# A change to a kernel

A Trainium2 kernel in Tile. Each change is traced through the code before it is run; then its result is given, and at the end why.

## The inputs

From the reference program:

~~~python
kernel_name = 'mk_xattn_ffn_d1_seqx_r2_5da952'
~~~

The reference program's inputs, by name, type and shape:

~~~text
x: float32 [16, 512, 512]
ctx_2048: float32 [16, 512, 1024]
mask_BxS2_if0: int32 [16, 512]
L0_xattn_W_in: float32 [512, 512]
L0_xattn_b_in: float32 [512]
L0_xattn_g_res: float32 [512]
L0_xattn_g_init: float32 [1024]
L0_ffn_W_r: float32 [512, 512]
L0_ffn_W_k: float32 [512, 512]
L0_ffn_W_v: float32 [512, 512]
L0_ffn_mu_r: float32 [512]
L0_ffn_mu_k: float32 [512]
~~~

## The kernel

This version passes the check below.

~~~python
import math
from contextlib import ExitStack
import numpy as np
import concourse.bass as bass
import concourse.tile as tile
from concourse import mybir
from concourse._compat import with_exitstack
F32 = mybir.dt.float32
F32R = mybir.dt.float32r
F16 = mybir.dt.float16
BF16 = mybir.dt.bfloat16
I32 = mybir.dt.int32
AF = mybir.ActivationFunctionType
ALU = mybir.AluOpType
AX = mybir.AxisListType
PSUM = bass.MemoryType.PSUM
DRAM = bass.MemoryType.DRAM
P = 128
ENGINES = ("tensor", "vector", "scalar", "gpsimd", "sync")
T = 512
D = 512
DG = 1024
NJ = 4
NC = 4
EPSILON = 0.001
BCOEF = float(np.exp(np.float32(-EPSILON)))
ADEC = -math.expm1(-EPSILON)
class InOrder:
    def __init__(self, tc):
        for name in ENGINES:
            setattr(self, name, InOrderEngine(tc, getattr(tc.nc, name)))
class InOrderEngine:
    def __init__(self, tc, engine):
        self._tc, self._engine = tc, engine
    def __getattr__(self, name):
        op = getattr(self._engine, name)
        def issue(*args, **kwargs):
            return self._tc.keep_in_program_order(op(*args, **kwargs))
        return issue
@with_exitstack
def block_kernel(
    ctx: ExitStack,
    tc: tile.TileContext,
    x: bass.AP,
    xT: bass.AP,
    cx: bass.AP,
    mask: bass.AP,
    winT: bass.AP,
    brow: bass.AP,
    ginit: bass.AP,
    wrT: bass.AP,
    wkT: bass.AP,
    wvT: bass.AP,
    cols_d: bass.AP,
    consts_d: bass.AP,
    tri_d: bass.AP,
    out: bass.AP,
):
    nc = InOrder(tc)
    NB = x.shape[0]
    cpool = ctx.enter_context(tc.tile_pool(name="cpool", bufs=1))
    wpool = ctx.enter_context(tc.tile_pool(name="wpool", bufs=1))
    xpool = ctx.enter_context(tc.tile_pool(name="xpool", bufs=3))
    rpool = ctx.enter_context(tc.tile_pool(name="rpool", bufs=2))
    apool = ctx.enter_context(tc.tile_pool(name="apool", bufs=4))
    gpool = ctx.enter_context(tc.tile_pool(name="gpool", bufs=5))
    hpool = ctx.enter_context(tc.tile_pool(name="hpool", bufs=4))
    tpool = ctx.enter_context(tc.tile_pool(name="tpool", bufs=2))
    spool = ctx.enter_context(tc.tile_pool(name="spool", bufs=3))
    dpool = ctx.enter_context(tc.tile_pool(name="dpool", bufs=3, space=DRAM))
    ps_mm = ctx.enter_context(tc.tile_pool(name="ps_mm", bufs=3, space=PSUM))
    ps_tr = ctx.enter_context(tc.tile_pool(name="ps_tr", bufs=4, space=PSUM))
    ps_c = ctx.enter_context(tc.tile_pool(name="ps_c", bufs=1, space=PSUM))
    x_of, raw_of, xh_of, mv_of, rs_of, s_of, cx_of, sq_of = ({} for _ in range(8))
    pc_of, pa_of, pk_of, pr_of, pw_of, tr_of, pm_of = ({} for _ in range(7))
    r2_of, y_of, pv_of, m_of, kr_of, ka_of, sg_of = ({} for _ in range(7))
    def load_raw(b):
        raw_of[b] = []
        for h in range(2):
            t = rpool.tile([P, 2, T], F32, tag="raw", name=f"raw{b}_{h}")
            nc.sync.dma_start(
                t, xT[b].rearrange("(p cc) t -> p cc t", cc=NC)[:, 2 * h : 2 * h + 2]
            )
            raw_of[b].append(t)
    def load_x(b):
        t = xpool.tile([P, NJ, D], F32, tag="x", name=f"x{b}")
        nc.sync.dma_start(t, x[b].rearrange("(p j) d -> p j d", j=NJ))
        x_of[b] = t
    def load_ctx(b, j):
        t = gpool.tile([P, DG], F32, tag="cx", name=f"cx{b}_{j}")
        nc.sync.dma_start(t, cx[b].rearrange("(p j) d -> p j d", j=NJ)[:, j])
        cx_of[(b, j)] = t
    tri = cpool.tile([P, P], F16, name="tri")
    ones = cpool.tile([P, P], F16, name="ones")
    consts = cpool.tile([P, 3, P], F32, name="consts")
    iota, scan_m, ident = consts[:, 0], consts[:, 1], consts[:, 2]
    b_bc = cpool.tile([P, D], F32, name="b_bc")
    g_bc = cpool.tile([P, D], F32, name="g_bc")
    cols = cpool.tile([P, 3, NC], F32, name="cols")
    g_c, mu = cols[:, 0], cols[:, 1:3]
    om = cpool.tile([P, 2, NC], F32, name="om")
    msk = cpool.tile([P, NC, NB], I32, name="msk")
    mhalf = cpool.tile([P, NJ], F32, name="mhalf")
    plug = cpool.tile([P, NB, NJ], I32, name="plug")
    wh, wl, wstage = {}, {}, {}
    def load_w(nm, src, tag):
        wstage[nm] = []
        for h in range(2):
            t = hpool.tile([P, 2, D], F32, tag=tag, name=f"ws{nm}{h}")
            for g in range(2):
                nc.sync.dma_start(t[:, g], src[:, 2 * h + g])
            wstage[nm] += [t[:, 0], t[:, 1]]
        wh[nm] = wpool.tile([P, NC, D], F32R, name=f"wh{nm}")
        wl[nm] = wpool.tile([P, NC, D], F32R, name=f"wl{nm}")
    def hi_w(nm, c):
        nc.scalar.copy(wh[nm][:, c], wstage[nm][c])
    def lo_w(nm, c, eng):
        eng.tensor_tensor(
            wl[nm][:, c], wstage[nm][c], wh[nm][:, c].bitcast(F32), ALU.subtract
        )
    def prep_wa_mean():
        gm = tpool.tile([P, NC, P], F32, tag="pv", name="gm")
        nc.vector.tensor_scalar(
            gm, g_c.unsqueeze(2).broadcast_to([P, NC, P]), 1.0 / D, None, ALU.mult
        )
        pm = ps_mm.tile([P, D], F32, tag="mm", name="pm")
        for c in range(NC):
            nc.tensor.matmul(
                pm, gm[:, c], wstage["a"][c], start=(c == 0), stop=(c == NC - 1)
            )
        pm_of["a"] = pm
    def prep_wa(c):
        w = wstage["a"][c]
        nc.vector.scalar_tensor_tensor(
            w, w, g_c[:, c : c + 1], pm_of["a"], ALU.mult, ALU.subtract
        )
        hi_w("a", c)
    hj = cpool.tile([P, 2, NC, NB], F32, name="hj")
    ohj = cpool.tile([P, NC, NB, NJ], F16, name="ohj")
    lh_of, cp_of = [], {}
    def limbs():
        lm = tpool.tile([P, NC, 3, NB], I32, tag="pv", name="lm")
        nc.vector.tensor_scalar(lm[:, :, 0], msk, 2047, None, ALU.bitwise_and)
        nc.vector.tensor_scalar(
            lm[:, :, 1], msk, 11, 2047, ALU.arith_shift_right, ALU.bitwise_and
        )
        nc.vector.tensor_scalar(lm[:, :, 2], msk, 22, None, ALU.arith_shift_right)
        lh = tpool.tile([P, NC, 3, NB], F16, tag="kr", name="lh")
        nc.vector.tensor_copy(lh, lm)
        pc = ps_c.tile([P, NC, 3, NB], F32, tag="c", name="pcum")
        for c in range(NC):
            for k in range(c + 1):
                nc.tensor.matmul(
                    pc[:, c], tri if k == c else ones, lh[:, k], start=(k == 0), stop=(k == c)
                )
        lh_of.append(pc)
    def boundaries():
        pc = lh_of.pop()
        cum = tpool.tile([P, 3, NC, NB], I32, tag="kr", name="cum")
        for w in range(3):
            nc.vector.tensor_copy(cum[:, w], pc[:, :, w])
        for w, sh in ((1, 11), (2, 22)):
            nc.vector.tensor_scalar(cum[:, w], cum[:, w], sh, None, ALU.logical_shift_left)
        neg = tpool.tile([P, NC, NB], I32, tag="sg", name="neg")
        v = cum[:, 0]
        nc.vector.memset(neg, -1)
        for t in (cum[:, 1], cum[:, 2], msk, neg):
            nc.gpsimd.tensor_tensor(v, v, t, ALU.add)
        nc.vector.tensor_scalar(neg, v, 31, T, ALU.arith_shift_right, ALU.bitwise_and)
        nc.gpsimd.tensor_tensor(v, v, neg, ALU.add)
        nc.vector.tensor_scalar(cum[:, 1], v, 2, None, ALU.arith_shift_right)
        nc.vector.tensor_scalar(cum[:, 2], v, 3, None, ALU.bitwise_and)
        nc.vector.tensor_copy(hj, cum[:, 1:3])
        nc.vector.tensor_tensor(
            ohj,
            hj[:, 1].unsqueeze(3).broadcast_to([P, NC, NB, NJ]),
            iota[:, 0:NJ].unsqueeze(1).unsqueeze(1).broadcast_to([P, NC, NB, NJ]),
            ALU.is_equal,
        )
    def make_plug(b0, n, eng):
        cp = ps_c.tile([P, n * (NJ + 1)], F32, tag="c", name=f"cp{b0}")
        cnt = cp[:, : n * NJ].rearrange("p (b j) -> p b j", j=NJ)
        pb = cp[:, n * NJ :]
        for b in range(b0, b0 + n):
            ohp = tpool.tile([P, NC, P], F16, tag="pv", name=f"ohp{b}")
            eng.tensor_tensor(
                ohp,
                hj[:, 0, :, b].unsqueeze(2).broadcast_to([P, NC, P]),
                iota.unsqueeze(1).broadcast_to([P, NC, P]),
                ALU.is_equal,
            )
            for c in range(NC):
                nc.tensor.matmul(
                    cnt[:, b - b0], ohp[:, c], ohj[:, c, b], start=(c == 0), stop=(c == NC - 1)
                )
        cp_of[b0] = cnt, pb
    def end_plug(b0, n):
        cnt, pb = cp_of.pop(b0)
        bm = spool.tile([P, n, NJ], F16, tag="bm", name=f"bm{b0}", bufs=1)
        nc.vector.tensor_scalar(bm, cnt, 1.0, None, ALU.min)
        for j in range(1, NJ):
            nc.vector.tensor_tensor(bm[:, :, j], bm[:, :, j], bm[:, :, j - 1], ALU.add)
        nc.tensor.matmul(pb, tri, bm[:, :, NJ - 1], start=True, stop=True)
        pf = spool.tile([P, n, NJ], F32, tag="pf", name=f"pf{b0}", bufs=1)
        nc.vector.tensor_tensor(pf, bm, pb.unsqueeze(2).broadcast_to([P, n, NJ]), ALU.add)
        nc.vector.tensor_scalar(pf, pf, -1.0, 0.0, ALU.add, ALU.max)
        nc.vector.tensor_copy(plug[:, b0 : b0 + n], pf)
    def x_hi(b, c, tag="xh"):
        pool = apool if tag == "xh" else hpool
        t = pool.tile([P, 2, T], F32R, tag=tag, name=f"xh{b}_{c}")
        nc.scalar.copy(t[:, 0], raw_of[b][c // 2][:, c % 2])
        xh_of[b, c] = t
    def x_lo(b, c, eng):
        t = xh_of[b, c]
        eng.tensor_tensor(
            t[:, 1], raw_of[b][c // 2][:, c % 2], t[:, 0].bitcast(F32), ALU.subtract
        )
    def stat1(b, j):
        if j == 0:
            mv_of[b] = (
                spool.tile([P, NJ, 6], F32, tag="st", name=f"st{b}"),
                spool.tile([P, NJ, 2], F32, tag="mv", name=f"mv{b}"),
            )
        st, mv = mv_of[b]
        nc.vector.bn_stats(st[:, j], x_of[b][:, j])
        nc.vector.bn_aggr(mv[:, j], st[:, j])
    def stat1_act(b):
        sm = spool.tile([P, NJ, 2], F32, tag="st", name=f"sm{b}")
        mv_of[b] = sm, spool.tile([P, NJ, 2], F32, tag="mv", name=f"mv{b}")
        for j in range(NJ):
            jk = tpool.tile([P, D], BF16, tag="junk", name=f"jm{b}_{j}", bufs=1)
            nc.scalar.activation(jk, x_of[b][:, j], AF.Copy, accum_out=sm[:, j, 0:1])
        nc.vector.tensor_scalar(sm[:, :, 1], sm[:, :, 0], -1.0 / D, None, ALU.mult)
        for j in range(NJ):
            jk = tpool.tile([P, D], BF16, tag="junk", name=f"jv{b}_{j}", bufs=1)
            nc.scalar.activation(
                jk, x_of[b][:, j], AF.Square, bias=sm[:, j, 1:2], accum_out=sm[:, j, 0:1]
            )
        nc.vector.tensor_scalar(mv_of[b][1][:, :, 1], sm[:, :, 0], 1.0 / D, None, ALU.mult)
    def stat1_end(b, dma=True):
        _, mv = mv_of.pop(b)
        rs = spool.tile([P, NJ], F32, tag="rs", name=f"rs{b}")
        nc.vector.tensor_scalar(rs, mv[:, :, 1], 1.0 + 1e-5, 1e-10, ALU.mult, ALU.add)
        nc.gpsimd.tensor_tensor(rs, rs, mhalf, ALU.pow)
        rs_of[b] = rs
        if dma:
            nc.gpsimd.dma_start(
                x_of[b], b_bc.unsqueeze(1).broadcast_to([P, NJ, D]), accum_op=ALU.add
            )
    def add_b(b, j, eng):
        eng.tensor_tensor(x_of[b][:, j], x_of[b][:, j], b_bc, ALU.add)
    def sq(b, j):
        if j == 0:
            sq_of[b] = spool.tile([P, NJ], F32, tag="sq", name=f"sq{b}")
        jk = tpool.tile([P, DG], BF16, tag="junk", name=f"jk{b}_{j}", bufs=1)
        nc.scalar.activation(jk, cx_of[b, j], AF.Square, accum_out=sq_of[b][:, j : j + 1])
    def sq_end(b):
        nc.vector.tensor_scalar(sq_of[b], sq_of[b], 1.0 / DG, 1e-5, ALU.mult, ALU.add)
        nc.gpsimd.tensor_tensor(sq_of[b], sq_of[b], mhalf, ALU.pow)
    def scan_u(b, j):
        u = cx_of[b, j][:, :D]
        nc.vector.scalar_tensor_tensor(
            u, u, sq_of[b][:, j : j + 1], g_bc, ALU.mult, ALU.mult
        )
    def scan_u2(b, j):
        u = cx_of[b, j][:, :D]
        nc.scalar.activation(u, u, AF.Copy, scale=sq_of[b][:, j : j + 1])
        nc.gpsimd.tensor_tensor(u, u, g_bc, ALU.mult)
    def scan_c(b, j):
        u = cx_of[b, j][:, :D]
        nc.vector.scalar_tensor_tensor(
            u, cx_of[b, j - 1][:, :D], ADEC, u, ALU.mult, ALU.add
        )
    def scan_mm(b):
        pc = ps_c.tile([P, D], F32, tag="c", name=f"pc{b}")
        nc.tensor.matmul(pc, scan_m, cx_of[b, NJ - 1][:, :D], start=True, stop=True)
        pc_of[b] = pc
        s_of[b] = dpool.tile([T, D], F32, tag="dr", name=f"dr{b}")
    def scan_s(b, j):
        u = cx_of[b, j][:, :D]
        nc.vector.scalar_tensor_tensor(u, pc_of[b], ADEC ** (j + 1), u, ALU.mult, ALU.add)
        nc.sync.dma_start(s_of[b].rearrange("(p j) d -> p j d", j=NJ)[:, j], u)
    def mm3(ps, lh, rh):
        n = 0
        for q, w in ((0, 0), (0, 1), (1, 0)):
            for c in range(NC):
                nc.tensor.matmul(
                    ps, lh(c, q, w), rh(c, q, w), start=(n == 0), stop=(n == 3 * NC - 1)
                )
                n += 1
    W2 = lambda nm, w: (wh, wl)[w][nm]
    def a_mm(b, j, pool=None):
        pool, tag = pool or (ps_mm, "mm")
        ps = pool.tile([P, D], F32, tag=tag, name=f"pa{b}_{j}")
        sl = slice(j * P, (j + 1) * P)
        mm3(ps, lambda c, q, w: xh_of[b, c][:, q, sl], lambda c, q, w: W2("a", w)[:, c])
        pa_of[b, j] = ps
    def a_mm4(b, banks):
        pss = []
        for j, (pool, tag) in enumerate(banks):
            pa_of[b, j] = pool.tile([P, D], F32, tag=tag, name=f"pa{b}_{j}")
            pss.append(pa_of[b, j])
        for n, (q, w) in enumerate(((0, 0), (0, 1), (1, 0))):
            for j in range(NJ):
                for c in range(NC):
                    nc.tensor.matmul(
                        pss[j],
                        xh_of[b, c][:, q, j * P : (j + 1) * P],
                        W2("a", w)[:, c],
                        start=(n == 0 and c == 0),
                        stop=(n == 2 and c == NC - 1),
                    )
    def a_end(b, j):
        xt = x_of[b][:, j]
        nc.vector.scalar_tensor_tensor(
            xt, pa_of.pop((b, j)), rs_of[b][:, j : j + 1], xt, ALU.mult, ALU.add
        )
    def gather(b, j):
        nc.gpsimd.indirect_dma_start(
            out=x_of[b][:, j],
            out_offset=None,
            in_=s_of[b],
            in_offset=bass.IndirectOffsetOnAxis(ap=plug[:, b, j : j + 1], axis=0),
            compute_op=ALU.add,
        )
    def stat2(b, j):
        st = spool.tile([P, 6], F32, tag="st2", name=f"st2{b}_{j}", bufs=4)
        mv = spool.tile([P, 2], F32, tag="mv2", name=f"mv2{b}_{j}", bufs=4)
        r = spool.tile([P, 2], F32, tag="r2", name=f"r2{b}_{j}", bufs=4)
        nc.vector.bn_stats(st, x_of[b][:, j])
        nc.vector.bn_aggr(mv, st)
        nc.vector.tensor_scalar(r[:, 0:1], mv[:, 1:2], 1e-5, None, ALU.add)
        nc.gpsimd.tensor_tensor(r[:, 0:1], r[:, 0:1], mhalf[:, 0:1], ALU.pow)
        r2_of[b, j] = (mv, r)
    def bias2(b, j):
        mv, r = r2_of[b, j]
        nc.vector.scalar_tensor_tensor(
            r[:, 1:2], mv[:, 0:1], -1.0, r[:, 0:1], ALU.mult, ALU.mult
        )
    def norm2(b, j):
        mv, r = r2_of.pop((b, j))
        y = tpool.tile([P, D], F32, tag="y", name=f"y{b}_{j}")
        nc.scalar.activation(
            y, x_of[b][:, j], AF.Identity, scale=r[:, 0:1], bias=r[:, 1:2]
        )
        y_of[b, j] = y
    def transp(b, j):
        if j == 0:
            tr_of[b] = [
                ps_tr.tile([P, T], F32, tag="tr", name=f"tr{b}_{c}") for c in range(NC)
            ]
        y = y_of.pop((b, j))
        for c in range(NC):
            nc.tensor.transpose(
                tr_of[b][c][:, j * P : (j + 1) * P], y[:, c * P : (c + 1) * P], ident
            )
    def mix_prev(b, w, c):
        pt, o = tr_of[b][c], om[:, w, c : c + 1]
        pv = tpool.tile([P, T], F32, tag="pv", name=f"pv{b}_{w}_{c}")
        nc.vector.memset(pv[:, 0:1], 0.0)
        nc.scalar.activation(pv[:, P:], pt[:, : T - P], AF.Copy, scale=o)
        nc.scalar.activation(pv[:, 1:P], pt[:, T - P : T - 1], AF.Copy, scale=o)
        pv_of[b, w, c] = pv
    def mix(b, w, c):
        pv = pv_of[b, w, c]
        nc.vector.scalar_tensor_tensor(
            pv, tr_of[b][c], mu[:, w, c : c + 1], pv, ALU.mult, ALU.add
        )
    def mix_hi(b, w, c):
        pv = pv_of[b, w, c]
        t = hpool.tile([P, 2, T], F32R, tag=f"m{w}", name=f"m{b}_{w}_{c}")
        nc.scalar.copy(t[:, 0], pv)
        m_of[b, w, c] = t
    def mix_lo(b, w, c):
        t = m_of[b, w, c]
        nc.vector.tensor_tensor(
            t[:, 1], pv_of.pop((b, w, c)), t[:, 0].bitcast(F32), ALU.subtract
        )
    def k_mm(b, d):
        ps = ps_mm.tile([P, T], F32, tag="mm", name=f"pk{b}_{d}")
        sl = slice(d * P, (d + 1) * P)
        mm3(ps, lambda c, q, w: W2("k", w)[:, c, sl], lambda c, q, w: m_of[b, 1, c][:, q])
        pk_of[b, d] = ps
    def k_relu(b, d):
        kr = tpool.tile([P, T], F32, tag="kr", name=f"kr{b}_{d}")
        nc.scalar.activation(kr, pk_of[b, d], AF.Relu)
        kr_of[b, d] = kr
    def k_sq(b, d):
        kr = kr_of[b, d]
        nc.vector.scalar_tensor_tensor(kr, pk_of.pop((b, d)), 0.0, kr, ALU.max, ALU.mult)
    def k_hi(b, d):
        kr = kr_of[b, d]
        t = hpool.tile([P, 2, T], F32R, tag="ka", name=f"ka{b}_{d}")
        nc.scalar.copy(t[:, 0], kr)
        ka_of[b, d] = t
    def k_lo(b, d, eng):
        t = ka_of[b, d]
        eng.tensor_tensor(t[:, 1], kr_of.pop((b, d)), t[:, 0].bitcast(F32), ALU.subtract)
    def r_mm(b, j):
        ps = ps_mm.tile([P, D], F32, tag="mm", name=f"pr{b}_{j}")
        sl = slice(j * P, (j + 1) * P)
        mm3(ps, lambda c, q, w: m_of[b, 0, c][:, q, sl], lambda c, q, w: W2("r", w)[:, c])
        pr_of[b, j] = ps
    def r_sig(b, j):
        sg = tpool.tile([P, D], F32, tag="sg", name=f"sg{b}_{j}")
        nc.scalar.activation(sg, pr_of.pop((b, j)), AF.Sigmoid)
        sg_of[b, j] = sg
    def v_mm(b, j):
        ps = ps_mm.tile([P, D], F32, tag="mm", name=f"pw{b}_{j}")
        sl = slice(j * P, (j + 1) * P)
        mm3(ps, lambda c, q, w: ka_of[b, c][:, q, sl], lambda c, q, w: W2("v", w)[:, c])
        pw_of[b, j] = ps
    def v_end(b, j):
        sg = sg_of.pop((b, j))
        nc.vector.tensor_tensor(sg, pw_of.pop((b, j)), sg, ALU.mult)
        nc.gpsimd.tensor_tensor(x_of[b][:, j], x_of[b][:, j], sg, ALU.add)
    def store(b, j0, j1):
        nc.sync.dma_start(
            out[b].rearrange("(p j) d -> p j d", j=NJ)[:, j0:j1], x_of[b][:, j0:j1]
        )
    def heat(n):
        ps = ps_tr.tile([P, D], F32, tag="tr", name=f"heat{n}")
        for _ in range(n):
            nc.tensor.matmul(ps, ones, hot, start=True, stop=True)
    DVE, POOL = nc.vector, nc.gpsimd
    nc.vector.memset(mhalf, -0.5)
    nc.vector.memset(ones, 1.0)
    hot = tpool.tile([P, D], F16, tag="y", name="hot")
    nc.vector.memset(hot, 0.0)
    warm = spool.tile([P, NJ], F32, tag="sq", name="warm")
    nc.scalar.activation(warm, mhalf, AF.Sigmoid)
    wsrc = {
        "a": winT.rearrange("(p cc) e -> p cc e", cc=NC),
        "k": wkT.rearrange("(cc p) e -> p cc e", p=P),
        "r": wrT.rearrange("(cc p) e -> p cc e", p=P),
        "v": wvT.rearrange("(cc p) e -> p cc e", p=P),
    }
    NA = min(3, NB)
    J = range(NJ)
    MM, TR, CC = (ps_mm, "mm"), (ps_tr, "tr"), (ps_c, "c")
    nc.scalar.dma_start(cols, cols_d)
    load_w("a", wsrc["a"], "ka")
    nc.scalar.dma_start(msk, mask)
    nc.scalar.dma_start(tri, tri_d)
    load_raw(0)
    nc.scalar.dma_start(consts, consts_d)
    for j in J:
        load_ctx(0, j)
    load_x(0)
    nc.scalar.dma_start(g_bc, ginit[0:D].partition_broadcast(P))
    nc.scalar.dma_start(b_bc, brow.partition_broadcast(P))
    load_raw(1)
    load_x(1)
    nc.vector.tensor_scalar(om, mu, -1.0, 1.0, ALU.mult, ALU.add)
    heat(9)
    limbs()
    prep_wa_mean()
    boundaries()
    for c in range(NC):
        x_hi(0, c)
        x_lo(0, c, POOL)
    for c in range(NC):
        prep_wa(c)
        if c:
            lo_w("a", c - 1, DVE)
    lo_w("a", 3, DVE)
    a_mm4(0, (MM, MM, MM, TR))
    nc.vector.tensor_scalar(g_bc, g_bc, BCOEF, None, ALU.mult)
    for j in J:
        sq(0, j)
    sq_end(0)
    for j in J:
        stat1(0, j)
        if j == 1:
            make_plug(0, min(4, NB), DVE)
    stat1_end(0, dma=False)
    for j in J:
        add_b(0, j, POOL)
    for j in J:
        scan_u(0, j)
        if j:
            scan_c(0, j)
    load_raw(2)
    for c in range(NC):
        x_hi(1, c, "m1")
        x_lo(1, c, DVE if c % 2 else POOL)
    for j in J:
        a_end(0, j)
    end_plug(0, min(4, NB))
    a_mm(1, 0, TR)
    scan_mm(0)
    for j in J:
        scan_s(0, j)
    for j in J:
        load_ctx(1, j)
    load_w("k", wsrc["k"], "ka")
    load_x(2)
    stat1_act(1)
    for j in J:
        gather(0, j)
    a_mm(1, 1, TR)
    a_mm(1, 2, TR)
    a_mm(1, 3, MM)
    stat1_end(1, dma=False)
    for c in range(NC):
        x_hi(2, c)
        x_lo(2, c, DVE if c % 2 else POOL)
    for j in J:
        add_b(1, j, DVE)
        a_end(1, j)
    a_mm(2, 0, MM)
    a_mm(2, 1, MM)
    for j in J:
        stat2(0, j)
        if j:
            bias2(0, j - 1)
            norm2(0, j - 1)
        if j == 2:
            transp(0, 0)
            transp(0, 1)
    a_mm(2, 2, MM)
    bias2(0, 3)
    norm2(0, 3)
    transp(0, 2)
    transp(0, 3)
    a_mm(2, 3, CC)
    load_w("r", wsrc["r"], "ka")
    for c in range(NC):
        hi_w("k", c)
        lo_w("k", c, POOL)
    mix_prev(0, 1, 0)
    mix(0, 1, 0)
    for c in range(NC):
        if c < 3:
            mix_prev(0, 1, c + 1)
        mix_hi(0, 1, c)
        mix_lo(0, 1, c)
        if c < 3:
            mix(0, 1, c + 1)
    for j in J:
        sq(1, j)
    sq_end(1)
    stat1_act(2)
    stat1_end(2, dma=False)
    for j in J:
        add_b(2, j, DVE)
        a_end(2, j)
    for j in J:
        scan_u2(1, j)
        if j:
            scan_c(1, j)
    load_raw(3)
    load_w("v", wsrc["v"], "ka")
    for nm in "rv":
        for c in range(NC):
            hi_w(nm, c)
            lo_w(nm, c, POOL)
    mix_prev(0, 0, 0)
    R_AT, V_AT = (8, 9, 11, 13), (10, 12, 14, 15)
    for i in range(NB):
        n1, n2, n3 = i + 1 < NB, i + 2 < NB, i + 3 < NB
        xa = n1 and i >= 2
        late = (4, 2)[i] if i < 2 else 0
        for s in range(16):
            if s < 4:
                if xa:
                    a_mm(i + 1, s)
            elif s < 8:
                k_mm(i, s - 4)
            elif s in R_AT:
                r_mm(i, R_AT.index(s))
            else:
                v_mm(i, V_AT.index(s))
            if s == 0 and i:
                v_end(i - 1, 3)
                store(i - 1, 2, 4)
                if n2:
                    load_x(i + 2)
            if xa and 1 <= s <= 4:
                a_end(i + 1, s - 1)
                gather(i + 1, s - 1)
            if s == 4 and i == 0 and n1:
                scan_mm(1)
                for j in J:
                    scan_s(1, j)
                for j in J:
                    if n2:
                        load_ctx(2, j)
            if i < 2 and n1 and s == 5:
                for j in J:
                    gather(i + 1, j)
            if s < 4:
                mix(i, 0, s)
                mix_hi(i, 0, s)
                if s < 3:
                    mix_prev(i, 0, s + 1)
                mix_lo(i, 0, s)
            if 5 <= s <= 8:
                k_relu(i, s - 5)
                k_sq(i, s - 5)
                k_hi(i, s - 5)
                k_lo(i, s - 5, DVE)
            o = 0 if xa else 3
            if n1 and 3 + o <= s <= 7 + o:
                if s > 3 + o:
                    bias2(i + 1, s - 4 - o)
                if s < 7 + o:
                    stat2(i + 1, s - 3 - o)
            o = 0 if xa else 2
            if n1 and s in (6 + o, 7 + o):
                norm2(i + 1, s - 6 - o)
            if n1 and s == 8 + o:
                transp(i + 1, 0)
                transp(i + 1, 1)
                norm2(i + 1, 2)
            if n1 and s == 9 + o:
                norm2(i + 1, 3)
            if n1 and s == 10 + o:
                transp(i + 1, 2)
                transp(i + 1, 3)
            if n2 and 3 <= s - late <= 6:
                sq(i + 2, s - late - 3)
                if s - late == 6:
                    sq_end(i + 2)
            if s - 1 in R_AT:
                r_sig(i, R_AT.index(s - 1))
            if s - 1 in V_AT:
                v_end(i, V_AT.index(s - 1))
            if n2 and i and s in (4, 7, 9):
                for j in {4: (0,), 7: (1, 2), 9: (3,)}[s]:
                    stat1(i + 2, j)
                if s == 9:
                    stat1_end(i + 2)
            t = s - late
            if n2 and t in (7, 8):
                scan_u2(i + 2, 2 * t - 14)
                scan_u2(i + 2, 2 * t - 13)
            if n2 and t in (8, 9):
                for j in ((1,), (2, 3))[t - 8]:
                    scan_c(i + 2, j)
            if n2 and t == 10:
                scan_mm(i + 2)
            if n2 and t in (10, 11):
                scan_s(i + 2, 2 * t - 20)
                scan_s(i + 2, 2 * t - 19)
                if t == 11 and n3:
                    for j in J:
                        load_ctx(i + 3, j)
            if n2 and i and 10 <= s <= 13:
                x_hi(i + 2, s - 10)
                x_lo(i + 2, s - 10, POOL)
                if s == 13 and n3:
                    load_raw(i + 3)
            if s == 14:
                store(i, 0, 2)
            o = 11 if xa else 12
            if n1 and o <= s <= o + 3:
                c = s - o
                if c == 0:
                    mix_prev(i + 1, 1, 0)
                    mix(i + 1, 1, 0)
                if c < 3:
                    mix_prev(i + 1, 1, c + 1)
                mix_hi(i + 1, 1, c)
                mix_lo(i + 1, 1, c)
                if c < 3:
                    mix(i + 1, 1, c + 1)
            if n1 and s == 15:
                mix_prev(i + 1, 0, 0)
            if s == 13 and i in (1, 4, 7):
                b0 = 4 * (i // 3 + 1)
                if b0 < NB:
                    make_plug(b0, min(4, NB - b0), DVE)
                    end_plug(b0, min(4, NB - b0))
    v_end(NB - 1, 3)
    store(NB - 1, 2, 4)
def prepare(inputs):
    A = {k: np.asarray(v) for k, v in inputs.items()}
    x = A["x"]
    NB = x.shape[0]
    c32 = np.ascontiguousarray
    q = np.arange(P)
    dlt = q[None, :] - q[:, None] - 1
    with np.errstate(under="ignore"):
        sc = np.where(dlt >= 0, np.exp(math.log(ADEC) * 4.0 * np.maximum(dlt, 0)), 0.0)
    return {
        "x": c32(x),
        "xT": c32(x.reshape(NB, P, NJ, D).transpose(0, 3, 2, 1)).reshape(NB, D, T),
        "cx": c32(A["ctx_2048"]),
        "mask": c32(A["mask_BxS2_if0"].reshape(NB, NC, P).transpose(2, 1, 0)),
        "winT": c32(A["L0_xattn_W_in"].T),
        "brow": c32(A["L0_xattn_b_in"]),
        "ginit": c32(A["L0_xattn_g_init"]),
        "wrT": c32(A["L0_ffn_W_r"].T),
        "wkT": c32(A["L0_ffn_W_k"].T),
        "wvT": c32(A["L0_ffn_W_v"].T),
        "cols_d": c32(
            np.stack(
                [
                    A["L0_xattn_g_res"].reshape(P, NC),
                    A["L0_ffn_mu_r"].reshape(NC, P).T,
                    A["L0_ffn_mu_k"].reshape(NC, P).T,
                ],
                axis=1,
            )
        ),
        "consts_d": np.stack(
            [np.tile(q.astype(np.float32), (P, 1)), sc.astype(np.float32), np.eye(P, dtype=np.float32)],
            axis=1,
        ),
        "tri_d": (q[:, None] < q[None, :]).astype(np.float16),
    }
def kernel(**inputs):
    import concourse.bacc as bacc
    from concourse.bass_utils import run_bass_kernel_spmd
    arrays = prepare(inputs)
    nc = bacc.Bacc("TRN2", target_bir_lowering=False, num_devices=1)
    args = {
        k: nc.dram_tensor(k, v.shape, mybir.dt.from_np(v.dtype), kind="ExternalInput").ap()
        for k, v in arrays.items()
    }
    o = nc.dram_tensor("out", arrays["x"].shape, F32, kind="ExternalOutput").ap()
    with tile.TileContext(nc) as tc:
        block_kernel(tc, **args, out=o)
    r = run_bass_kernel_spmd(nc, [arrays], core_ids=[0])
    return r.results[0]["out"]
~~~

## The check

Each version is built for the chip and then run in the instruction-level simulator with its race detector on. The run must end, and the outputs must be finite and agree with the reference within bounds. A version can fail by a data race, a semaphore race, a deadlock, NaN or inf, wrong values, a read of memory that it has not written, or a refusal by the build. The simulator fills memory that was never written with NaN and refuses most reads of bytes that still belong to an earlier tile. Tile gives a tile its slot at its first write; tiles of one tag take their slots in the order in which the code first writes them, while other ready work may be reordered; a deadlock over slots is found when the kernel is built. The race detector takes semaphore waits and drains, with what follows from them, as order. Queue order serves between TensorE's matmuls and transposes, except in the row-tile case below; on another engine it does not order a compute instruction's write after an earlier compute instruction's read, whatever the distance. It also counts as data races, when nothing orders them, two engines on one PSUM bank and 32-partition quadrant, reads included; two matmuls from different row tiles of one tiling mode into one bank and quadrant; and two Pool instructions in which different Q7 cores both read or both write the same 16 partitions, the cores being counted from each operand's start partition. A wait on an engine's compute instruction covers its earlier compute instructions. Most reads of SBUF or PSUM bytes last written under another tensor's name are refused, padding included.

## Change 1, to the kernel above

~~~diff
--- before.py
+++ after.py
@@ -118,17 +118,16 @@
         eng.tensor_tensor(
             wl[nm][:, c], wstage[nm][c], wh[nm][:, c].bitcast(F32), ALU.subtract
         )
-    def prep_wa_mean():
-        gm = tpool.tile([P, NC, P], F32, tag="pv", name="gm")
+    def mean_g():
+        pm_of["g"] = tpool.tile([P, NC, P], F32, tag="pv", name="gm")
         nc.vector.tensor_scalar(
-            gm, g_c.unsqueeze(2).broadcast_to([P, NC, P]), 1.0 / D, None, ALU.mult
-        )
-        pm = ps_mm.tile([P, D], F32, tag="mm", name="pm")
-        for c in range(NC):
-            nc.tensor.matmul(
-                pm, gm[:, c], wstage["a"][c], start=(c == 0), stop=(c == NC - 1)
-            )
-        pm_of["a"] = pm
+            pm_of["g"], g_c.unsqueeze(2).broadcast_to([P, NC, P]), 1.0 / D, None, ALU.mult
+        )
+        pm_of["a"] = ps_mm.tile([P, D], F32, tag="mm", name="pm")
+    def mean_w(c):
+        nc.tensor.matmul(
+            pm_of["a"], pm_of["g"][:, c], wstage["a"][c], start=(c == 0), stop=(c == NC - 1)
+        )
     def prep_wa(c):
         w = wstage["a"][c]
         nc.vector.scalar_tensor_tensor(
@@ -231,12 +230,14 @@
             jk = tpool.tile([P, D], BF16, tag="junk", name=f"jm{b}_{j}", bufs=1)
             nc.scalar.activation(jk, x_of[b][:, j], AF.Copy, accum_out=sm[:, j, 0:1])
         nc.vector.tensor_scalar(sm[:, :, 1], sm[:, :, 0], -1.0 / D, None, ALU.mult)
+    def stat1_act2(b):
+        sm, mv = mv_of[b]
         for j in range(NJ):
             jk = tpool.tile([P, D], BF16, tag="junk", name=f"jv{b}_{j}", bufs=1)
             nc.scalar.activation(
                 jk, x_of[b][:, j], AF.Square, bias=sm[:, j, 1:2], accum_out=sm[:, j, 0:1]
             )
-        nc.vector.tensor_scalar(mv_of[b][1][:, :, 1], sm[:, :, 0], 1.0 / D, None, ALU.mult)
+        nc.vector.tensor_scalar(mv[:, :, 1], sm[:, :, 0], 1.0 / D, None, ALU.mult)
     def stat1_end(b, dma=True):
         _, mv = mv_of.pop(b)
         rs = spool.tile([P, NJ], F32, tag="rs", name=f"rs{b}")
@@ -244,9 +245,11 @@
         nc.gpsimd.tensor_tensor(rs, rs, mhalf, ALU.pow)
         rs_of[b] = rs
         if dma:
-            nc.gpsimd.dma_start(
-                x_of[b], b_bc.unsqueeze(1).broadcast_to([P, NJ, D]), accum_op=ALU.add
-            )
+            add_b_dma(b)
+    def add_b_dma(b):
+        nc.gpsimd.dma_start(
+            x_of[b], b_bc.unsqueeze(1).broadcast_to([P, NJ, D]), accum_op=ALU.add
+        )
     def add_b(b, j, eng):
         eng.tensor_tensor(x_of[b][:, j], x_of[b][:, j], b_bc, ALU.add)
     def sq(b, j):
@@ -257,6 +260,10 @@
     def sq_end(b):
         nc.vector.tensor_scalar(sq_of[b], sq_of[b], 1.0 / DG, 1e-5, ALU.mult, ALU.add)
         nc.gpsimd.tensor_tensor(sq_of[b], sq_of[b], mhalf, ALU.pow)
+    def sq_end1(b, j):
+        r = sq_of[b][:, j : j + 1]
+        nc.vector.tensor_scalar(r, r, 1.0 / DG, 1e-5, ALU.mult, ALU.add)
+        nc.gpsimd.tensor_tensor(r, r, mhalf[:, 0:1], ALU.pow)
     def scan_u(b, j):
         u = cx_of[b, j][:, :D]
         nc.vector.scalar_tensor_tensor(
@@ -295,21 +302,19 @@
         sl = slice(j * P, (j + 1) * P)
         mm3(ps, lambda c, q, w: xh_of[b, c][:, q, sl], lambda c, q, w: W2("a", w)[:, c])
         pa_of[b, j] = ps
-    def a_mm4(b, banks):
-        pss = []
-        for j, (pool, tag) in enumerate(banks):
+    def a_pass(b, js, n, banks=()):
+        for j, (pool, tag) in zip(js, banks):
             pa_of[b, j] = pool.tile([P, D], F32, tag=tag, name=f"pa{b}_{j}")
-            pss.append(pa_of[b, j])
-        for n, (q, w) in enumerate(((0, 0), (0, 1), (1, 0))):
-            for j in range(NJ):
-                for c in range(NC):
-                    nc.tensor.matmul(
-                        pss[j],
-                        xh_of[b, c][:, q, j * P : (j + 1) * P],
-                        W2("a", w)[:, c],
-                        start=(n == 0 and c == 0),
-                        stop=(n == 2 and c == NC - 1),
-                    )
+        q, w = ((0, 0), (0, 1), (1, 0))[n]
+        for c in range(NC):
+            for j in js:
+                nc.tensor.matmul(
+                    pa_of[b, j],
+                    xh_of[b, c][:, q, j * P : (j + 1) * P],
+                    W2("a", w)[:, c],
+                    start=(n == 0 and c == 0),
+                    stop=(n == 2 and c == NC - 1),
+                )
     def a_end(b, j):
         xt = x_of[b][:, j]
         nc.vector.scalar_tensor_tensor(
@@ -438,129 +443,131 @@
     NA = min(3, NB)
     J = range(NJ)
     MM, TR, CC = (ps_mm, "mm"), (ps_tr, "tr"), (ps_c, "c")
-    nc.scalar.dma_start(cols, cols_d)
+    def mix_step(b, w, c):
+        if c == 0:
+            mix_prev(b, w, 0)
+            mix(b, w, 0)
+        if c < 3:
+            mix_prev(b, w, c + 1)
+        mix_hi(b, w, c)
+        mix_lo(b, w, c)
+        if c < 3:
+            mix(b, w, c + 1)
+    nc.sync.dma_start(cols, cols_d)
+    nc.scalar.dma_start(msk, mask)
     load_w("a", wsrc["a"], "ka")
-    nc.scalar.dma_start(msk, mask)
     nc.scalar.dma_start(tri, tri_d)
     load_raw(0)
     nc.scalar.dma_start(consts, consts_d)
     for j in J:
         load_ctx(0, j)
+    nc.scalar.dma_start(g_bc, ginit[0:D].partition_broadcast(P))
+    load_raw(1)
     load_x(0)
-    nc.scalar.dma_start(g_bc, ginit[0:D].partition_broadcast(P))
-    nc.scalar.dma_start(b_bc, brow.partition_broadcast(P))
-    load_raw(1)
     load_x(1)
+    nc.sync.dma_start(b_bc, brow.partition_broadcast(P))
+    load_raw(2)
+    heat(3)
+    mean_g()
     nc.vector.tensor_scalar(om, mu, -1.0, 1.0, ALU.mult, ALU.add)
-    heat(9)
+    mean_w(0)
+    mean_w(1)
     limbs()
-    prep_wa_mean()
+    mean_w(2)
+    mean_w(3)
     boundaries()
     for c in range(NC):
         x_hi(0, c)
         x_lo(0, c, POOL)
     for c in range(NC):
         prep_wa(c)
-        if c:
-            lo_w("a", c - 1, DVE)
-    lo_w("a", 3, DVE)
-    a_mm4(0, (MM, MM, MM, TR))
+    for c in range(NC):
+        lo_w("a", c, DVE)
+    a_pass(0, J, 0, (MM, MM, MM, TR))
+    make_plug(0, 1, DVE)
+    a_pass(0, J, 1)
+    end_plug(0, 1)
+    a_pass(0, J, 2)
     nc.vector.tensor_scalar(g_bc, g_bc, BCOEF, None, ALU.mult)
     for j in J:
         sq(0, j)
-    sq_end(0)
-    for j in J:
-        stat1(0, j)
-        if j == 1:
-            make_plug(0, min(4, NB), DVE)
-    stat1_end(0, dma=False)
-    for j in J:
-        add_b(0, j, POOL)
-    for j in J:
+        sq_end1(0, j)
         scan_u(0, j)
         if j:
             scan_c(0, j)
-    load_raw(2)
     for c in range(NC):
         x_hi(1, c, "m1")
-        x_lo(1, c, DVE if c % 2 else POOL)
-    for j in J:
+        x_lo(1, c, POOL)
+    a_pass(1, (0, 1), 0, (TR, TR))
+    a_pass(1, (0, 1), 1)
+    for j in J:
+        stat1(0, j)
+    stat1_end(0, dma=False)
+    scan_mm(0)
+    a_pass(1, (0, 1), 2)
+    for j in J:
+        scan_s(0, j)
+    stat1_act(1)
+    stat1_act2(1)
+    stat1_end(1, dma=False)
+    for j in J:
+        add_b(0, j, POOL)
         a_end(0, j)
-    end_plug(0, min(4, NB))
-    a_mm(1, 0, TR)
-    scan_mm(0)
-    for j in J:
-        scan_s(0, j)
-    for j in J:
-        load_ctx(1, j)
     load_w("k", wsrc["k"], "ka")
-    load_x(2)
-    stat1_act(1)
     for j in J:
         gather(0, j)
-    a_mm(1, 1, TR)
     a_mm(1, 2, TR)
     a_mm(1, 3, MM)
-    stat1_end(1, dma=False)
     for c in range(NC):
         x_hi(2, c)
-        x_lo(2, c, DVE if c % 2 else POOL)
-    for j in J:
-        add_b(1, j, DVE)
+        x_lo(2, c, DVE if c < 2 else POOL)
+    for j in J:
+        load_ctx(1, j)
+    load_x(2)
+    load_w("r", wsrc["r"], "ka")
+    for j in J[:3]:
         a_end(1, j)
     a_mm(2, 0, MM)
-    a_mm(2, 1, MM)
     for j in J:
         stat2(0, j)
         if j:
             bias2(0, j - 1)
             norm2(0, j - 1)
         if j == 2:
+            a_mm(2, 1, MM)
             transp(0, 0)
             transp(0, 1)
+    a_end(1, 3)
     a_mm(2, 2, MM)
     bias2(0, 3)
     norm2(0, 3)
     transp(0, 2)
     transp(0, 3)
     a_mm(2, 3, CC)
-    load_w("r", wsrc["r"], "ka")
     for c in range(NC):
         hi_w("k", c)
         lo_w("k", c, POOL)
-    mix_prev(0, 1, 0)
-    mix(0, 1, 0)
     for c in range(NC):
-        if c < 3:
-            mix_prev(0, 1, c + 1)
-        mix_hi(0, 1, c)
-        mix_lo(0, 1, c)
-        if c < 3:
-            mix(0, 1, c + 1)
+        mix_step(0, 1, c)
     for j in J:
         sq(1, j)
     sq_end(1)
     stat1_act(2)
+    stat1_act2(2)
     stat1_end(2, dma=False)
     for j in J:
-        add_b(2, j, DVE)
         a_end(2, j)
-    for j in J:
-        scan_u2(1, j)
-        if j:
-            scan_c(1, j)
     load_raw(3)
     load_w("v", wsrc["v"], "ka")
-    for nm in "rv":
-        for c in range(NC):
-            hi_w(nm, c)
-            lo_w(nm, c, POOL)
-    mix_prev(0, 0, 0)
+    for c in range(NC):
+        hi_w("r", c)
+        lo_w("r", c, POOL)
+    MIXK = {1: 12, 2: 30, 3: 45}
+    SCAN = {1: -6, 2: 12, 3: 24}
     R_AT, V_AT = (8, 9, 11, 13), (10, 12, 14, 15)
     for i in range(NB):
         n1, n2, n3 = i + 1 < NB, i + 2 < NB, i + 3 < NB
         xa = n1 and i >= 2
-        late = (4, 2)[i] if i < 2 else 0
         for s in range(16):
             if s < 4:
                 if xa:
@@ -571,6 +578,9 @@
                 r_mm(i, R_AT.index(s))
             else:
                 v_mm(i, V_AT.index(s))
+            if i == 0 and s == 0 and n1:
+                make_plug(1, min(3, NB - 1), DVE)
+                end_plug(1, min(3, NB - 1))
             if s == 0 and i:
                 v_end(i - 1, 3)
                 store(i - 1, 2, 4)
@@ -578,35 +588,32 @@
                     load_x(i + 2)
             if xa and 1 <= s <= 4:
                 a_end(i + 1, s - 1)
-                gather(i + 1, s - 1)
-            if s == 4 and i == 0 and n1:
-                scan_mm(1)
-                for j in J:
-                    scan_s(1, j)
-                for j in J:
-                    if n2:
-                        load_ctx(2, j)
-            if i < 2 and n1 and s == 5:
+            g = 4 if i == 2 else 1
+            if xa and g <= s <= g + 3:
+                gather(i + 1, s - g)
+            if i == 0 and s == 4:
+                for c in range(NC):
+                    hi_w("v", c)
+                    lo_w("v", c, POOL)
+            if i < 2 and n1 and s == (6, 8)[i]:
+                add_b_dma(i + 1)
                 for j in J:
                     gather(i + 1, j)
-            if s < 4:
-                mix(i, 0, s)
-                mix_hi(i, 0, s)
-                if s < 3:
-                    mix_prev(i, 0, s + 1)
-                mix_lo(i, 0, s)
+            t = s - (2 if i == 2 else 0)
+            if 0 <= t < 4:
+                mix_step(i, 0, t)
             if 5 <= s <= 8:
                 k_relu(i, s - 5)
                 k_sq(i, s - 5)
                 k_hi(i, s - 5)
                 k_lo(i, s - 5, DVE)
-            o = 0 if xa else 3
+            o = (4, 6, 2)[i] if i < 3 else 0
             if n1 and 3 + o <= s <= 7 + o:
                 if s > 3 + o:
                     bias2(i + 1, s - 4 - o)
                 if s < 7 + o:
                     stat2(i + 1, s - 3 - o)
-            o = 0 if xa else 2
+            o = (2, 4, 2)[i] if i < 3 else 0
             if n1 and s in (6 + o, 7 + o):
                 norm2(i + 1, s - 6 - o)
             if n1 and s == 8 + o:
@@ -618,10 +625,6 @@
             if n1 and s == 10 + o:
                 transp(i + 1, 2)
                 transp(i + 1, 3)
-            if n2 and 3 <= s - late <= 6:
-                sq(i + 2, s - late - 3)
-                if s - late == 6:
-                    sq_end(i + 2)
             if s - 1 in R_AT:
                 r_sig(i, R_AT.index(s - 1))
             if s - 1 in V_AT:
@@ -631,21 +634,26 @@
                     stat1(i + 2, j)
                 if s == 9:
                     stat1_end(i + 2)
-            t = s - late
-            if n2 and t in (7, 8):
-                scan_u2(i + 2, 2 * t - 14)
-                scan_u2(i + 2, 2 * t - 13)
-            if n2 and t in (8, 9):
-                for j in ((1,), (2, 3))[t - 8]:
-                    scan_c(i + 2, j)
-            if n2 and t == 10:
-                scan_mm(i + 2)
-            if n2 and t in (10, 11):
-                scan_s(i + 2, 2 * t - 20)
-                scan_s(i + 2, 2 * t - 19)
-                if t == 11 and n3:
-                    for j in J:
-                        load_ctx(i + 3, j)
+            for b in range(1, NB):
+                t = 16 * i + s - SCAN.get(b, 16 * (b - 2))
+                if 3 <= t <= 6 and b > 1:
+                    sq(b, t - 3)
+                    if t == 6:
+                        sq_end(b)
+                if t in (7, 8):
+                    scan_u2(b, 2 * t - 14)
+                    scan_u2(b, 2 * t - 13)
+                if t in (8, 9):
+                    for j in ((1,), (2, 3))[t - 8]:
+                        scan_c(b, j)
+                if t == 10:
+                    scan_mm(b)
+                if t in (10, 11):
+                    scan_s(b, 2 * t - 20)
+                    scan_s(b, 2 * t - 19)
+                    if t == 11 and b + 1 < NB:
+                        for j in J:
+                            load_ctx(b + 1, j)
             if n2 and i and 10 <= s <= 13:
                 x_hi(i + 2, s - 10)
                 x_lo(i + 2, s - 10, POOL)
@@ -653,20 +661,10 @@
                     load_raw(i + 3)
             if s == 14:
                 store(i, 0, 2)
-            o = 11 if xa else 12
-            if n1 and o <= s <= o + 3:
-                c = s - o
-                if c == 0:
-                    mix_prev(i + 1, 1, 0)
-                    mix(i + 1, 1, 0)
-                if c < 3:
-                    mix_prev(i + 1, 1, c + 1)
-                mix_hi(i + 1, 1, c)
-                mix_lo(i + 1, 1, c)
-                if c < 3:
-                    mix(i + 1, 1, c + 1)
-            if n1 and s == 15:
-                mix_prev(i + 1, 0, 0)
+            for b in range(1, NB):
+                t = 16 * i + s - MIXK.get(b, 16 * (b - 1) + 11)
+                if 0 <= t < 4:
+                    mix_step(b, 1, t)
             if s == 13 and i in (1, 4, 7):
                 b0 = 4 * (i // 3 + 1)
                 if b0 < NB:
~~~

### Trace

1. Hunks, in order.
- `prep_wa_mean` becomes `mean_g` and `mean_w(c)`: tag `pv` (gm), one `mm` bank.
- `stat1_act` is cut in two, and `add_b_dma` is taken out of `stat1_end`: x tiles, `b_bc`.
- `sq_end1` works on one column of `sq`.
- `a_mm4` becomes `a_pass`: the same matmuls, with c outside j.
- `mix_step` wraps mix_prev, mix, mix_hi and mix_lo: tags `pv`, `m0`, `m1`, and the tr banks.
- The prologue is reordered: DMA queues, a plug for batch 0 alone, x_hi(1), and the a_mm and a_end order.
- The main loop gets the tables `MIXK` and `SCAN`, a second plug, moved gathers and new stat2/norm2 offsets.

2. Mean and limbs. gm takes one of two `pv` slots (`tpool`, bufs=2), and lm in `limbs` takes the other. The pm group stays open in an `mm` bank while pcum accumulates in the `c` bank. Could pcum's starts clear pm's bits? The Trainium skill's PSUM page limits the clear to the bank and quadrants written, and the banks differ. `ohp0` comes later, when both slots have had their last readers. Closed.

3. `a_pass`. For batch 0 the four accumulators are three `mm` banks and one `tr` bank. Each gets start at n=0, c=0 and stop at n=2, c=3, so there is one group per bank. pm is last read by `prep_wa`, ahead of `a_pass`, which frees its slot. `make_plug(0, 1)` uses the `c` bank after pcum's readers in `boundaries`. Closed.

4. Bias. Is `b_bc` still added once per batch? Batch 0: `add_b(0, j, POOL)`. Batches 1 and 2: `add_b_dma(i + 1)` at i=0, s=6 and i=1, s=8. Batch 3 onward: `stat1_end(i + 2)` with the default dma. Statistics for batches 0 to 2 are read before any add to x. Values agree.

5. Prologue banks. `tr`: heat, pa0_3, pa1_0, pa1_1, then pa1_2 on heat's freed slot. tr0's four tiles need a_end(0,3) and a_end(1,0..2), all issued before `transp(0, 0)`. `mm`: pa1_3, pa2_0 and pa2_1 follow a_end(0,*); pa2_2 needs `a_end(1, 3)`, printed just before it. pa2_3 takes the `c` bank after scan_s(0,*), and cp1 follows a_end(2,3). No cycle.

6. Staging. `ka` has four slots: wsa, wsk, then wsr after lo_w a, and wsv after lo_w k. ka0_2 needs wsv0 freed; lo_w("v") is at i=0, s=4, and k_hi(0,0) is at s=5. On sync, `load_raw(1)` waits for x_lo(0,*), whose raw0 is already queued; `load_raw(2)` waits for x_lo(1,*), which needs raw1 and ctx0, both queued ahead. Closed.

7. Scan. b=1: t = s+6, so scan_u2 is at s=1,2, scan_mm at s=4, scan_s at s=4,5 and gather at s=6. b=2: t=3 at flat index 15, scan_s at i=1, s=6,7, gather at s=8. b=3: scan_s at i=2, s=2,3, gather from s=4 with `g = 4`. b=4: scan_s at i=2, s=10,11, gather at i=3, s=1. Each gather follows its rows. Plug columns 1 to 3 are written at i=0, s=0, before gather(1). Closed.

8. Norm offsets. i=0: stat2 at s=7..10, bias2 at 8..11, norm2 at 8,9,10,11, and each bias2 comes before its norm2 in the same step. i=1: stat2 at 9..12, bias2 at 10..13, norm2 at 10..13, transp at 12 and 14. i=2: gather(3,j) at 4+j, stat2 at 5+j, transp at 10 and 12. All four column blocks are in tr before the mix at s=12, s=14 and s=13 respectively.

9. `pv` slots under `mix_step`. Step c=0 does mix_prev(0), mix(0), mix_prev(1), mix_hi(0), mix_lo(0), mix(1): two slots at the peak, one live at the end. Steps 1 and 2 each also end with one live, the tile for c+1. Step 3 frees it. A sequence started beside an unfinished one would need three slots. Do two ever overlap?

10. By hand. b=1: `MIXK` 12, so w=1 runs at indices 12..15 and w=0 at i=1, s=0..3: apart. b=2: 30..33, that is i=1, s=14,15 and i=2, s=0,1; w=0 is delayed by `s - (2 if i == 2 else 0)` to s=2..5: apart. b=3: 45..48, that is i=2, s=13,14,15 and i=3, s=0. For i=3 the delay is 0, so `mix_step(3, 0, 0)` also falls at s=0. Batch 3 exists, since the prologue has `load_raw(3)` unconditionally. b=4: 59..62, i=3, s=11..14: apart.

11. Order at i=3, s=0. `mix_step(i, 0, t)` stands above the `MIXK` loop, so w=0 step 0 comes first and w=1 step 3 second. On entry pv3_1_3 is live from step 2 at i=2, s=15; its only release is `mix_lo(3, 1, 3)`. mix_prev(3,0,0) takes the second slot. mix_prev(3,0,1) then starts with `nc.vector.memset(pv[:, 0:1], 0.0)`, the first write of a third `pv` tile. Slot one waits for mix_lo(3,1,3), and slot two for mix_lo(3,0,0). Both are `nc.vector.tensor_tensor` calls issued after that memset.

12. Could reordering bring a mix_lo ahead? `nc = InOrder(tc)` passes every op through `keep_in_program_order`, so VectorE holds the memset ahead of both mix_lo. The memset waits for a slot that only a later VectorE instruction frees. `tpool` has bufs=2, and the `pv` request in `mix_prev` gives no override. The cycle closes.

13. Weighing. No value, race or uninitialised-read fault turned up in the places followed. The slot cycle at i=3, s=0 does not depend on timing, and a slot deadlock is found when the kernel is built, ahead of any simulation. The forecast is a deadlock over tag `pv`.

Verdict before the run: it deadlocks (chance of passing: 4 in 100).

### Result

The version deadlocked.

~~~text
DeadlockException: Deadlock detected!
Tile pv3_0_1_2063 (needed by I-2065, InstActivation from kernel.py::38) is waiting for a slot of tag 'pv' of pool 'tpool' (bufs=2); all of that tag's slots are held by pv3_0_0_2058, pv3_1_3_2032.
Tile pa4_3_2124 (needed by I-2125, InstMatmult from kernel.py::38) is waiting for a slot of tag 'mm' of pool 'ps_mm' (bufs=3); all of that tag's slots are held by pa4_0_2040, pa4_1_2074, pa4_2_2099.
If the tiles on a line above must be live at the same time, raise bufs= for their tag or give some of them another tag.
  line 721, in kernel: with tile.TileContext(nc) as tc:
~~~

## Trying a fix

Steps 10 to 12 found it: `3: 45` puts `mix_step(3, 1, 3)` at i=3, s=0, behind `mix_step(3, 0, 0)`. The message's pv3_0_1_2063 waits while pv3_0_0_2058 and pv3_1_3_2032 hold both `pv` slots. Starting batch 3 one index earlier ends it at s=15; pa4_3_2124 is downstream.

~~~diff
--- before.py
+++ after.py
@@ -563,5 +563,5 @@
         hi_w("r", c)
         lo_w("r", c, POOL)
-    MIXK = {1: 12, 2: 30, 3: 45}
+    MIXK = {1: 12, 2: 30, 3: 44}
     SCAN = {1: -6, 2: 12, 3: 24}
     R_AT, V_AT = (8, 9, 11, 13), (10, 12, 14, 15)
~~~

Batch 3's w=1 steps now run at i=2, s=12 to 15, so no `pv` tile is live when w=0 starts at i=3, s=0. At s=12 the last two transposes stand above the mix loop, so all columns are written first. The `m1` tiles were last read by `k_mm` at s=7. The other batches stay apart. The remaining risk is a race or later slot cycle in the many moved lines, which the build never reached. Chance of passing: 84 in 100.

The patched version passed the check.

The patch cures the fault for the check: batch 3's w=1 sequence ends before w=0 begins, though the patched version was not run on a chip. It gives up one index of delay, so the first mix shares s=12 with the last transposes. Delaying batch 3's w=0 start in `t = s - (2 if i == 2 else 0)` would also keep the two sequences apart. "which the build never reached" holds for the race check; moved lines ahead of I-2065 were already being ordered.

## Why change 1 failed

The deciding rule comes from the code and the message: `tpool` has `bufs=2` for tag `pv`, and `InOrder` keeps each engine's instructions in program order.

Both holders end with their `mix_lo`, and each `mix_lo` needs its `mix_hi`. Both `mix_hi` are `nc.scalar.copy` calls issued on ScalarE after the activation that waits, so neither slot can be freed.

Before change 1, batch 3's w=1 sequence ran at i=2, s=11..14, and had ended before w=0 began.

On a chip. The build stops while the instructions are being ordered, so no program exists and nothing reaches a chip.

The trace in hindsight. The forecast was right. Steps 10 and 11 decided it: the collision at i=3, s=0 and the third `pv` tile, with the two holders the message names.

Step 12 names a different stuck instruction from the one in the message: "The memset waits for a slot that only a later VectorE instruction frees." The message gives I-2065, an InstActivation; the reported block is on ScalarE. The memset is also issued ahead of both `mix_lo`, so the VectorE cycle exists in program order, but it is not the one reported.

The indices recounted in step 10 stand for the failing version; in the patched version batch 3's become 44..47. `SCAN` and the norm offsets are unchanged, so the closing of step 7 holds in that run. In step 8 the mix at i=2 moves from s=13 to s=12, where the last transposes are still issued above it.

To carry over. When software-pipelined sequences sharing a `bufs=2` tag are rescheduled by a start table, work out each sequence's first and last flat index for every batch. Where two meet in one step, count live tiles in the order the code issues them.
